# A change to a kernel

A Trainium2 kernel in Tile. Each change is traced through the code before it is run; then its result is given, and at the end why.

## The inputs

From the reference program:

~~~python
kernel_name = 'mk_gnn_preln_d1_gnn_r8_e49cb8'
_drawn_inputs = setup_inputs
def setup_inputs(seed: int=0):
    np.random.seed(seed)
    _w = jnp.asarray
    def _rec_inputs():
        import jax
        import jax.numpy as jnp
        _gk = jax.random.key(seed)
        x = -0.0003713 + 1 * jax.random.normal(jax.random.fold_in(_gk, 1), (6250, 256), jnp.float32)
        src = jax.random.randint(jax.random.fold_in(_gk, 2), (100000,), 0, 6250, jnp.int32)
        dst = jax.random.randint(jax.random.fold_in(_gk, 3), (100000,), 0, 6250, jnp.int32)
        _o = jnp.argsort(dst, stable=True)
        src = src[_o]
        dst = dst[_o]
        return (x, src, dst)
    x, src, dst = _rec_inputs()
    def _L0_gnn_setup():
        import jax, jax.numpy as jnp
        import numpy as np
        N = 6250
        E = 100000
        C = 256
        NOUT = 64
        NL = 4
        def _glorot(key, shape):
            fan_in, fan_out = (shape[-2], shape[-1])
            lim = np.sqrt(6.0 / (fan_in + fan_out)).astype(np.float32)
            return jax.random.uniform(key, shape, jnp.float32, -lim, lim)
        key = jax.random.key(seed)
        ks = jax.random.split(key, 16)
        inp = {'x': jax.random.normal(ks[0], (N, C), jnp.float32), 'src': jax.random.randint(ks[1], (E,), 0, N, jnp.int32), 'dst': jax.random.randint(ks[2], (E,), 0, N, jnp.int32), 'W1s': _glorot(ks[3], (NL - 1, C, C)), 'b1s': jax.random.normal(ks[4], (NL - 1, C), jnp.float32) * 0.01, 'W2s': _glorot(ks[5], (NL - 1, C, C)), 'b2s': jax.random.normal(ks[6], (NL - 1, C), jnp.float32) * 0.01, 'W3s': _glorot(ks[7], (NL - 1, C, C)), 'b3s': jax.random.normal(ks[8], (NL - 1, C), jnp.float32) * 0.01, 'cW1': _glorot(ks[9], (C, C)), 'cb1': jax.random.normal(ks[10], (C,), jnp.float32) * 0.01, 'cW2': _glorot(ks[11], (C, NOUT)), 'cb2': jax.random.normal(ks[12], (NOUT,), jnp.float32) * 0.01, 'cW3': _glorot(ks[13], (NOUT, C)), 'cb3': jax.random.normal(ks[14], (C,), jnp.float32) * 0.01}
        return inp
    _L0_gnn_all = _L0_gnn_setup()
    _L0_gnn_in = {k: v for k, v in _L0_gnn_all.items() if k in ('W1s', 'b1s', 'W2s', 'b2s', 'W3s', 'b3s', 'cW1', 'cb1', 'cW2', 'cb2', 'cW3', 'cb3')}
    del _L0_gnn_all
    return {'x': x, 'src': src, 'dst': dst, 'L0_gnn_W1s': _L0_gnn_in['W1s'], 'L0_gnn_b1s': _L0_gnn_in['b1s'], 'L0_gnn_W2s': _L0_gnn_in['W2s'], 'L0_gnn_b2s': _L0_gnn_in['b2s'], 'L0_gnn_W3s': _L0_gnn_in['W3s'], 'L0_gnn_b3s': _L0_gnn_in['b3s'], 'L0_gnn_cW1': _L0_gnn_in['cW1'], 'L0_gnn_cb1': _L0_gnn_in['cb1'], 'L0_gnn_cW2': _L0_gnn_in['cW2'], 'L0_gnn_cb2': _L0_gnn_in['cb2'], 'L0_gnn_cW3': _L0_gnn_in['cW3'], 'L0_gnn_cb3': _L0_gnn_in['cb3']}
def setup_inputs(seed=0):
    import zlib
    import numpy as np
    out = dict(_drawn_inputs(seed))
    spreads = {}
    factors = {'x': 36.531,
     'L0_gnn_b1s': 64.0,
     'L0_gnn_b2s': 39.015,
     'L0_gnn_b3s': 29.823,
     'L0_gnn_cb1': 200.0,
     'L0_gnn_cb2': 200.0,
     'L0_gnn_cb3': 200.0}
    for name, (base, spread) in spreads.items():
        noise = np.random.default_rng([zlib.crc32(name.encode()), seed]).standard_normal(out[name].shape)
        drawn = base * np.exp(spread * noise) if base else spread * noise
        out[name] = jnp.asarray(drawn.astype(out[name].dtype))
    for name, factor in factors.items():
        out[name] = (out[name] * factor).astype(out[name].dtype)
    return out
~~~

## The kernel

This version passes the check below. Parts that the changes do not touch are left out, as marked.

~~~python
from contextlib import ExitStack
import concourse.bass as bass
import concourse.tile as tile
from concourse import mybir
from concourse.masks import make_identity
from concourse._compat import with_exitstack
F32 = mybir.dt.float32
I32 = mybir.dt.int32
U8 = mybir.dt.uint8
F32R = mybir.dt.float32r
BF16 = mybir.dt.bfloat16
AF = mybir.ActivationFunctionType
OP = mybir.AluOpType
PSUM = bass.MemoryType.PSUM
DRAM = bass.MemoryType.DRAM
P = 128
# ... lines 17 to 36 left out
):
    nc = tc.nc
    N, C = x.shape
    (E,) = src.shape
    NLAYER = W1s.shape[0]
    NOUT = cW2.shape[1]
    EPS = 1e-5
    KC = C // P
# ... lines 45 to 67 left out
    lo = const.tile([P, NSLOT], F32, name="lo")
    off = const.tile([1, NSLOT], I32, name="off")
    slots = dram.tile([P * NSLOT, 1], I32, name="slots")
    tables = [dram.tile([N + 1, C], F32, name=f"table{l}") for l in range(NLAYER + 1)]
# ... lines 72 to 107 left out
    with tc.tile_pool(name="prep", bufs=1) as prep, tc.tile_pool(
        name="norm", bufs=2
    ) as norm, tc.tile_pool(
        name="prep_ps", bufs=2, space=PSUM
    ) as pps, tc.tile_pool(name="prep_ps1", bufs=1, space=PSUM) as pps1:
# ... lines 113 to 146 left out
        before = prep.tile([P, P], F32, name="before")
        nc.vector.tensor_scalar(before, before_i, 0.0, None, op0=OP.is_gt)
# ... lines 149 to 161 left out
        tiles = prep.tile([P, NB], F32, name="tiles")
# ... lines 163 to 169 left out
        nc.tensor.matmul(prior, before, cnt, start=True, stop=True)
# ... lines 171 to 197 left out
        slot = prep.tile([P, EC], I32, name="slot")
# ... lines 199 to 201 left out
        nc.vector.tensor_scalar(slot, slot, 7, None, op0=OP.arith_shift_right)
        addr = prep.tile([P, EC], I32, name="addr")
        nc.vector.scalar_tensor_tensor(addr, lane, float(NSLOT), slot, op0=OP.mult, op1=OP.add)
# ... lines 205 to 216 left out
        held = prep.tile([P, NSLOT], I32, name="held")
# ... lines 218 to 224 left out
        nc.vector.tensor_scalar(idx, held, 7, None, op0=OP.arith_shift_right)
# ... lines 226 to 229 left out
    def load_w(name, ap):
        k = ap.shape[0] // P
        w = wpool.tile([P, k, ap.shape[1]], F32, name=name)
        nc.scalar.dma_start(out=w, in_=ap.rearrange("(k p) n -> p k n", p=P))
        return w
# ... lines 235 to 247 left out
    for l in range(NLAYER):
        layers.append((
            load_w(f"w1_{l}", W1s[l]), load_b(f"b1_{l}", b1s[l]),
            load_w(f"w2_{l}", W2s[l]), load_b(f"b2_{l}", b2s[l]),
            load_w(f"w3_{l}", W3s[l]), load_bcast(f"b3_{l}", b3s[l]),
# ... lines 253 to 255 left out
    head = (load_w("cw1", cW1), load_b("cb1", cb1), load_w("cw2", cW2), load_b("cb2", cb2),
            cw3, load_bcast("cb3", cb3))
    work = ctx.enter_context(tc.tile_pool(name="work", bufs=2))
    gath = ctx.enter_context(tc.tile_pool(name="gath", bufs=24))
    hots = ctx.enter_context(tc.tile_pool(name="hots", bufs=AHEAD + 4))
    ps_e = ctx.enter_context(tc.tile_pool(name="ps_e", bufs=3, space=PSUM))
    ps_m = ctx.enter_context(tc.tile_pool(name="ps_m", bufs=5, space=PSUM))
    def aggregate(table):
        rows, hot, at = {}, {}, {}
# ... lines 265 to 272 left out
        with tc.manual_schedule(engines={mybir.EngineType.DVE}):
            for j in range(AHEAD):
                ready(j)
            for j in range(NTILE):
                if j % GR == 0:
                    _, at = nc.values_load_multi_w_load_instructions(
# ... lines 279 to 287 left out
    def dense(hin, k, w, b, m, width, name):
        mc = -(-m // P)
        mp = min(m, P)
        ht = work.tile([P, KC, GN * P], F32, name=name)
        for i in range(mc):
            ps = ps_m.tile([P, GN * P], F32, name="ps")
# ... lines 294 to 298 left out
    def mlp(weights, mid, table):
        w1, b1, w2, b2, w3, b3 = weights
        for t0, n in groups:
            width = n * P
            ht = work.tile([P, KC, GN * P], F32, name="ht")
            for c in range(KC):
                ps = ps_m.tile([P, GN * P], F32, name="ps")
# ... lines 306 to 309 left out
            h1 = dense(ht, KC, w1, b1, C, width, "h1")
            h2 = dense(h1, KC, w2, b2, mid, width, "h2")
            if table is None:
                xt = load_x(work, t0, n)
                nc.gpsimd.tensor_tensor(xt[:, :n, :], xt[:, :n, :],
                                        b3[:, None, :].to_broadcast([P, n, C]), OP.add)
                o = work.tile([P, GN, C], F32, name="o")
            for i in range(0, n, 2):
                m = min(2, n - i)
                ps = ps_m.tile([P, 2, C], F32, name="ps")
                for q in range(m):
                    cols = slice((i + q) * P, (i + q + 1) * P)
                    if table is None:
                        nc.tensor.matmul(ps[:, q, :], h2[:mid, 0, cols], w3, start=True, stop=True)
                    else:
                        for c in range(KC):
                            nc.tensor.matmul(ps[:, q, :], h2[:, c, cols], w3[:, c, :],
# ... lines 327 to 336 left out
    for l in range(NLAYER):
        aggregate(tables[l])
        mlp(layers[l], C, tables[l + 1])
    aggregate(tables[NLAYER])
# ... lines 341 to 362 left out
):
    nc = tc.nc
    N, C = x.shape
    (E,) = src.shape
    NLAYER = W1s.shape[0]
    NOUT = cW2.shape[1]
    EPS = 1e-5
    KC = C // P
# ... lines 371 to 377 left out
    assert NT <= STEP and STEP * GD <= 256
    W = 512
# ... lines 380 to 388 left out
    assert NT % CH == 0
# ... lines 390 to 394 left out
    assert NSUB < P and 96 <= FULL < P and FULL % 16 == 0 and 0 < REST <= EC - P
# ... lines 396 to 407 left out
    assert sorted(made) == sorted(place_of) and sum(gone[-3]) == panels[0][0] and gone[-2] == panels[-1] and all(n == gone[0][1] for _, n in gone[:-1]) and sorted(
# ... lines 409 to 411 left out
    left = [T * sum(n for _, n in gone[:q]) for q in range(NQ + 1)]
# ... lines 413 to 415 left out
    assert sorted(b for o in over for b in o) == sorted(own) and max(map(len, over)) == 4
# ... lines 417 to 421 left out
    ps_m = ctx.enter_context(tc.tile_pool(name="ps_m", bufs=2, space=PSUM))
# ... lines 423 to 429 left out
    late_ends = const.tile([P, NO, 2], I32, name="late")
    const.tile([P, 160], U8, name="align2")
    rel = const.tile([P, left[NQ] // T, len(ROUNDS), len(ROUNDS[0]), P // Q], BF16, name="rel")
    colf = const.tile([P, P], F32, name="colf")
    cols = const.tile([P, HW], BF16, name="cols")
    lanes = const.tile([P, P], BF16, name="lanes")
    eps = const.tile([P, 1], F32, name="eps")
    wrong = const.tile([P, 6], F32, name="wrong")
    one = const.tile([P, 1], F32, name="one")
    amiss = const.tile([1, 1], F32, name="amiss")
    tables = [dram.tile([N, C], F32, name=f"table{l}") for l in range(NLAYER + 1)]
    split_d = dram.tile([1, 2 * E], F32, name="split_d")
    ends_d = dram.tile([1, 2 * (E + P)], I32, name="ends_d")
    w31d = [dram.tile([P, (KC + 1) * C], F32, name=f"w31_{l}") for l in range(NLAYER)]
    mats = [dram.tile([P, NT // CH, n, CH * P], U8, name=f"mat{p}") for p, (_, n) in enumerate(stock)]
    def rows_io(ap, t0, n, sb, load, queue=nc.sync):
        done = []
        whole = n if t0 + n < NT or LAST == P else n - 1
        if whole:
            d = ap[t0 * P:(t0 + whole) * P, :].rearrange("(t p) c -> p t c", p=P)
            s = sb[:, :whole, :]
            done.append(queue.dma_start(out=s if load else d, in_=d if load else s))
        if whole < n:
            for r0, r1 in ((0, LAST // 16 * 16), (LAST // 16 * 16, LAST)):
                d = ap[(t0 + whole) * P + r0:(t0 + whole) * P + r1, :]
                s = sb[r0:r1, whole, :]
                done.append(queue.dma_start(out=s if load else d, in_=d if load else s))
        return done
    def load_w(name, ap, pool, queue, **kw):
        k = ap.shape[0] // P
        w = pool.tile([P, k, ap.shape[1]], F32, name=name, **kw)
        queue.dma_start(out=w, in_=ap.rearrange("(k p) n -> p k n", p=P))
        return w
    def load_biases():
        R = 3 * NLAYER + 2
        rows = clT.rearrange("p a q s -> p (a q s)").bitcast(F32)[:R, :C]
        nc.gpsimd.memset(rows, 0.0)
        def bring():
            r = 0
            for ap in (b1s, cb1, b2s, b3s, cb2):
                n, c = ap.shape if len(ap.shape) == 2 else (1, ap.shape[0])
                flat = ap if len(ap.shape) == 2 else ap.rearrange("(o c) -> o c", o=1)
                for c0 in range(0, max(c, P), c):
                    nc.sync.dma_start(out=rows[r:r + n, c0:c0 + c], in_=flat)
                r += n
        bias = const.tile([P, KC, R], F32, name="bias")
        def turn():
            ps = ps_m.tile([P, W], F32, name="ps")
            for k in range(KC):
                nc.tensor.transpose(ps[:, k * R:(k + 1) * R], rows[:, k * P:(k + 1) * P],
                                    ident[:R, :R])
            return lambda: nc.scalar.copy(bias, ps[:, :KC * R].rearrange("p (k r) -> p k r", k=KC))
        n = NLAYER + 1
        return bring, turn, ([bias[:, :, l] for l in range(n)],
                             [bias[:, :, n + l] for l in range(NLAYER)] + [bias[:, :, R - 1]],
# ... lines 485 to 503 stand in the diff
                nc.tensor.matmul(ps[:, :C], left, box["w1"][:, k, :], start=(k == 0),
                                 stop=(k == KC - 1))
            return lambda: nc.scalar.copy(box["w"][:, i, :], ps[:, :C])
        open_copies = []
        def shut():
            for f in open_copies:
# ... lines 510 to 524 stand in the diff
            if l == 0:
                turn()()
            open_copies.append(times(KC, l, box))
            yield
            shut()
            w1 = right_of(l + 1)
            nc.sync.dma_start(out=w31d[l], in_=box["w"].rearrange("p k c -> p (k c)"))
    paced, asks, pending = [], [], []
    def after(ins, reason, what=None):
        what = paced if what is None else what
        if what:
            tc.add_manual_dep(
                ins.ins, what[0],
                mybir.DependencyInfo(mybir.DependencyClass.Sync,
                                     mybir.DependencyReason.DATA),
                reason=reason,
            )
    def ask(n):
        for _ in range(min(n, len(asks))):
            to, e, at = asks.pop(0)
            got = nc.gpsimd.indirect_dma_start(
                out=to, out_offset=None, in_=e[:, :],
                in_offset=bass.IndirectOffsetOnAxis(ap=at, axis=1),
            )
            after(got, "edges are asked for a few at a time")
    def look(pool):
        FAR = 1 << 20
        FC = 8
        FR = EB // FC // 16 * 16
        FP = NSUB
        assert FR < FP and (EB - FR * FC) % (FP - FR) == 0 and (EB - FR * FC) // (FP - FR) <= FC
        firsts_i = pool.tile([P, FC], I32, name="firsts_i", bufs=1)
        nc.vector.memset(firsts_i, FAR)
        with nc.allow_non_contiguous_dma(reason="each tile's first destination"):
            for r0, r1, n in ((0, FR, FC), (FR, FP, (EB - FR * FC) // (FP - FR))):
                nc.sync.dma_start(out=firsts_i[r0:r1, :n], in_=bass.AP(
                    tensor=dst.tensor, offset=dst.offset + r0 * FC * P,
                    ap=[[n * P, r1 - r0], [P, n]]))
        lows = pool.tile([P, NSUB], F32, name="near", bufs=1)
        nc.gpsimd.iota(lows, pattern=[[64, NSUB]], base=0, channel_multiplier=0,
                       allow_small_or_imprecise_dtypes=True)
        halves = pool.tile([P, 3], I32, name="halves", bufs=1)
        nc.gpsimd.iota(halves[:, 0:1], pattern=[[0, 1]], base=0, channel_multiplier=1)
        place_i = pool.tile([P, NQ, PW], I32, name="near_i", bufs=1)
        for q, (b, _) in enumerate(gone):
            nc.gpsimd.iota(place_i[:, q, :], pattern=[[1, PW]], base=T * b, channel_multiplier=0)
        R = FULL + 1
        first_root = pool.tile([P, 1], F32, name="first_root", bufs=1)
        nc.vector.memset(first_root, 1.0)
        nc.scalar.activation(first_root, first_root, AF.Sqrt)
        run = pool.tile([P, EC + 1], I32, name="run", bufs=1)
        srcs = pool.tile([P, EC], I32, name="srcs", bufs=1)
        nc.vector.memset(run[96:], FAR)
        nc.gpsimd.memset(srcs[96:], 0)
        nc.vector.tensor_scalar(halves[:, 1:2], halves[:, 0:1], 1, None, op0=OP.arith_shift_right)
        nc.vector.tensor_scalar(halves[:, 2:3], halves[:, 0:1], 1, None, op0=OP.bitwise_and)
# ... lines 581 to 586 left out
        some = pool.tile([P, NQ, PW], F32, name="junk", bufs=1)
# ... lines 588 to 592 left out
        yield
        for e, to, m in ((dst, run, EC + 1), (src, srcs, EC)):
            nc.sync.dma_start(out=to[:FULL, :m], in_=bass.AP(tensor=e.tensor, offset=e.offset,
                                                              ap=[[EC, FULL], [1, m]]))
            nc.sync.dma_start(out=to[FULL:R, :REST],
                                in_=e[FULL * EC:E].rearrange("(o e) -> o e", o=1))
        yield
# ... lines 600 to 620 left out
        ps = ps_m.tile([P, W], F32, name="ps")
# ... lines 622 to 624 left out
        def store(to, of, rest):
            of = of.rearrange("p e t -> p (e t)")
            cut = 2 * FULL * EC
            nc.scalar.dma_start(out=to[0:1, :cut].rearrange("o (p x) -> (o p) x", p=FULL),
                                in_=of[:FULL])
            nc.scalar.dma_start(out=to[0:1, cut:cut + 2 * rest], in_=of[FULL:R, :2 * rest])
        chunk = pool.tile([P, EC], I32, name="chunk", bufs=1)
        split = pool.tile([P, EC, 2], F32, name="split", bufs=2)
        yield
        at = pool.tile([P, 1], F32, name="at_f", bufs=1)
# ... lines 635 to 643 left out
        yield
# ... lines 645 to 653 left out
        for q, (b, _) in enumerate(gone):
            nc.gpsimd.iota(place[:, q:q + 1], pattern=[[0, 1]], base=T * P * b,
                           channel_multiplier=P, allow_small_or_imprecise_dtypes=True)
        yield
# ... lines 658 to 674 left out
        yield
# ... lines 676 to 680 left out
        yield
# ... lines 682 to 684 left out
        yield
# ... lines 686 to 693 left out
        yield
        compare(9, GSUB + 1)
        sign(2)
        yield
# ... lines 698 to 706 left out
        assert sum(n for _, n in parts_of) == GSUB
# ... lines 708 to 716 left out
        yield
# ... lines 718 to 736 left out
        yield
        ps = ps_m.tile([P, W], F32, name="ps")
# ... lines 739 to 759 left out
        for q, (_, n) in enumerate(gone):
            asks.append((gds[:n * T, q].rearrange("p e t -> p (e t)"), ends_d,
                         from_i[:n * T, q:q + 1]))
        yield
        down = pool.tile([P, EC], BF16, name="junk", bufs=1)
        nc.vector.tensor_tensor(down[:R], run[:R, 1:EC + 1], run[:R, :EC], OP.is_lt)
        yield
        nc.vector.tensor_reduce(wrong[:R, 0:1], down[:R], axis=mybir.AxisListType.X, op=OP.max)
        yield
        def divided(i):
            q0, n = parts_of[i]
            w = taken.pop(i)
            for j, o in enumerate((cT, loT)):
                if j:
                    yield
                for k0 in range(0, n, 3):
                    m = min(3, n - k0)
                    ps = ps_m.tile([P, W], F32, name="ps")
# ... lines 778 to 787 left out
        yield from divided(0)
        windows(2)
        yield
# ... lines 791 to 801 left out
        nc.vector.tensor_scalar(rest, rest, float(P), None, op0=OP.is_gt)
        nc.vector.tensor_reduce(wrong[:, 5:6], rest, axis=mybir.AxisListType.XY, op=OP.max)
        yield
# ... lines 805 to 822 left out
        yield
        ask(len(asks) - NQ - parts_of[2][1])
        yield from divided(1)
        yield
# ... lines 827 to 835 left out
        yield
        ask(len(asks))
        yield from divided(2)
# ... lines 839 to 849 left out
        yield
        for t, o in ((fs, idx), (fd, rel)):
            ps = ps_m.tile([P, W], F32, name="ps")
            for q, (_, n) in enumerate(gone):
# ... lines 854 to 857 left out
        def places(ps=ps):
# ... lines 859 to 865 left out
        yield
    def verdict():
        bad = ps_m.tile([P, W], F32, name="ps")
# ... lines 869 to 873 left out
    def normed(pool, ps_t, ps_z):
# ... lines 875 to 879 left out
        assert nc.vector.BN_STATS_DIM == 6 and C % 4 == 0
# ... lines 881 to 911 left out
        def settle(s):
            while stds and stds[0][0] <= s:
                _, t0, m, std, both = stds.pop(0)
# ... lines 915 to 928 left out
        def turn(s):
            n = pairs[s][1]
            hs = h.pop(s)
            pt = ps_t.tile([P, W], F32, name="agg")
# ... lines 933 to 939 left out
        def times(s):
            n = pairs[s][1]
            t = ht.pop(s)
            zp[s] = ps_z.tile([P, W], F32, name="bp")
            for i in range(n):
                for c in range(KC):
                    mm = nc.tensor.matmul(zp[s][:, i * C:(i + 1) * C], t[:, c, i * P:(i + 1) * P],
                                          w1[:, c, :], start=(c == 0), stop=(c == KC - 1))
# ... lines 948 to 968 left out
                i0, n, k = four(s)
                nc.vector.tensor_tensor(XY[:, i0:i0 + n, C:], zs[k][:, :n, :],
                                        XY[:, i0:i0 + n, :C].bitcast(F32), OP.subtract)
        def keep(s):
            if four(s):
                i0, n, k = four(s)
                rows_io(tables[0], i0, n, zs[k], False)
        load(0, 0, HEAD)
        yield
        load(0, HEAD)
        w1 = load_w("w1_0", W1s[0], pool, nc.sync, bufs=1)
        load(G)
        load(2 * G)
        yield
        moments(0)
        yield
        settle(0)
        yield
        first_moments = ((1, 2), (3, 4), (5, 6))
        assert [k for ks in first_moments for k in ks] == [*range(1, len(first_moments) + LEAD)]
        for s in range(len(pairs) + 6):
            if s == 1:
                load(3 * G)
            if s <= len(first_moments):
                settle(s + LEAD)
            if s % (G // 2) == 0 and s and s * 2 + 3 * G < NT:
                load(s * 2 + 3 * G)
            for lag, f in ((4, out), (5, high), (0, scale), (2, turn), (3, times), (-LEAD, moments),
                           (5, low), (6, keep)):
                if f is moments and s < len(first_moments):
                    for k in first_moments[s]:
                        f(k)
                elif 0 <= s - lag < len(pairs) - 2 * (f is keep):
                    f(s - lag)
            if s >= len(first_moments):
                settle(s + LEAD - 1)
            yield
    with tc.manual_schedule():
        with tc.tile_pool(name="prep", bufs=2) as prep, tc.tile_pool(
            name="ps_t", bufs=2, space=PSUM
        ) as ps_t, tc.tile_pool(name="ps_z", bufs=3, space=PSUM) as ps_z:
            looked = look(prep)
            rows = normed(prep, ps_t, ps_z)
            next(rows)
            next(looked)
            next(rows)
            next(looked)
            make_identity(nc, ident)
            nc.vector.memset(eps, EPS)
            bring_biases, turn_biases, (b1, b2, b3) = load_biases()
            ahead_w = fused(prep, [W3s[l] for l in range(NLAYER)],
                            [W1s[l + 1] for l in range(NLAYER - 1)] + [cW1], bring_biases, turn_biases, b3)
            next(rows)
            next(looked)
            next(rows)
            for t, pattern in ((cols, [[1, NT], [STEP, GD]]), (lanes, [[1, P]]), (colf, [[1, P]])):
# ... lines 1025 to 1041 stand in the diff
            for _ in range(8):
                nc.tensor.matmul(still, XY[:, 1, :P], XY[:, 0, :], start=True, stop=True)
        work = ctx.enter_context(tc.tile_pool(name="work", bufs=1, reuse_waits="tile"))
        mat, counts = {}, {}
        weights = {}
        def load_weights(l):
            w2 = load_w("w2", W2s[l] if l < NLAYER else cW2, work, nc.sync)
            if l < NLAYER:
                w3 = work.tile([P, KC + 1, C], F32, name="w3")
                nc.sync.dma_start(out=w3.rearrange("p k c -> p (k c)"), in_=w31d[l])
            else:
                w3 = spare[:, C:2 * C]
                for h in range(2):
                    nc.sync.dma_start(out=w3[h * NOUT:(h + 1) * NOUT, :], in_=cW3)
                row = spare[:, 2 * C:3 * C]
                nc.sync.dma_start(out=row, in_=bass.AP(tensor=cb3.tensor, offset=cb3.offset,
                                                       ap=[[0, P], [1, C]]))
                w3 = (w3, row)
            weights[l] = w2, w3
        batches = [(s, q0) for b in made for s in (2 * b, 2 * b + 1)
                   for q0 in range(0, GSUB, BATCH)]
        hot = {}
        pairs = {}
        def pair(hots, k):
            if k < len(batches):
                s = batches[k][0]
                pairs[s] = hots.tile([P, 2, GSUB, 2], BF16, name="pairs", bufs=3)
                nc.scalar.copy(pairs[s], clT[:, :, :, s - S0, None].to_broadcast([P, 2, GSUB, 2]))
        def one_hot(o, values, which, n):
            shape = [P, BATCH, n // 2, 2]
            nc.vector.tensor_tensor(
                o.rearrange("p q (n t) -> p q n t", t=2),
                values.rearrange("p (n t) -> p n t", t=2)[:, None, :, :].to_broadcast(shape),
                which[:, :, None, :].to_broadcast(shape), OP.is_equal)
        def low_hot(hots, k):
            if k < len(batches):
                s, q0 = batches[k]
                lo = hots.tile([P, BATCH, P], BF16, name="lo", bufs=2)
                one_hot(lo, lanes, pairs[s][:, 1, q0:q0 + BATCH, :], P)
                hot[k] = [lo]
        def high_hot(hots, k):
            if k < len(batches):
                s, q0 = batches[k]
                hi = hots.tile([P, BATCH, HW], BF16, name="hi", bufs=2)
                one_hot(hi, cols, pairs[s][:, 0, q0:q0 + BATCH, :], HW)
                hot[k].append(hi)
        def build(hots, ats, ps_b):
            each = GSUB // BATCH
            pair(hots, 0)
            for k in range(2):
                low_hot(hots, k)
                high_hot(hots, k)
            step = 0
            for k, (s, q0) in enumerate(batches):
                b, half = divmod(s, 2)
                if half == 0 and q0 == 0:
                    at = counts[b] = ats.tile([P, NT, P], U8, name="at", bufs=3)
# ... lines 1099 to 1101 left out
                for q in range(0, BATCH, 2):
                    bp = ps_b.tile([P, W], F32, name="bp")
# ... lines 1104 to 1124 left out
                    yield
        CHUNKS = [0, 1, 3, 4, 5, 6, 2]
        assert 4 // panels[0][1] == 1 and sorted(CHUNKS) == [*range(NT // CH)]
# ... lines 1128 to 1135 left out
            at = pool.tile([P, 4, CH * P], U8, name="at", bufs=bufs)
# ... lines 1137 to 1140 left out
        due, jobs, now, free = [], [], [0], [0]
        def later(n, fn):
            due.append((now[0] + n, fn))
        def job(first, last, fn):
            jobs.append((now[0] + first, now[0] + last, fn))
        queue, lock = [], [0]
        def step(visit):
# ... lines 1148 to 1152 left out
            if now[0] < max(first, free[0]) or not (visit or last <= now[0] or rush):
                return
            g["steps"].pop(0)()
            lock[0] = now[0] + (1 if g["hurry"] else 2)
            free[0] = now[0] + (2 if g["hurry"] or rush else 3 if g["brisk"] else 4)
            g["since"] = now[0]
            if g["steps"]:
                g["first"], g["last"] = now[0] + g["far"], now[0] + g["far"] + (0 if g["brisk"] else SPAN)
            else:
                queue.pop(0)
        def tick(layer):
            now[0] += 1
            run = [f for t, f in due if t <= now[0]]
            due[:] = [(t, f) for t, f in due if t > now[0]]
# ... lines 1167 to 1169 left out
            for task in list(jobs):
                first, last, fn = task
                if max(first, lock[0]) <= now[0] and (visit or last <= now[0]):
# ... lines 1173 to 1177 left out
        held = set()
# ... lines 1179 to 1186 left out
        def reload(l, j):
            if (l, j) in used and (l, j) in kept and l < NLAYER:
                wanted.append((l, j))
                bring()
        def bring():
            while wanted:
                l, j = wanted[0]
                if lent[0] < BACK:
                    z, of = work.tile([P, 1, C], F32, name="back", bufs=BACK), 0
# ... lines 1196 to 1212 left out
        def bring_inputs(b0, n):
            assert layers[NLAYER].sent == len(layers[NLAYER].order)
            assert layers[NLAYER].done == layers[NLAYER].n
            inputs[b0] = [gath.tile([P, C], F32, name="rows") for _ in range(n)]
            for i, t in enumerate(inputs[b0]):
                rows_io(x, b0 + i, 1, t[:, None, :], True)
            def biased():
                for t in inputs[b0]:
                    nc.vector.tensor_tensor(t, t, weights[NLAYER][1][1], OP.add)
            later(2, biased)
        def mlp(l, b0, n, h1, hurry, far, brisk=False):
            w = n * P
            end = l == NLAYER
# ... lines 1226 to 1229 left out
            h2 = []
            def bank():
                return (ps_a.tile([P, W], F32, name="agg") if end and hurry else
                        ps_m.tile([P, W], F32, name="ps"))
            def second(i):
                if i == 0:
                    h2.append(work.tile([P, KC, W], F32, name="h2"))
                ps = bank()
                if twin:
                    v = w // 2
                    for c in range(KC):
                        for h in range(2):
                            mm = nc.tensor.matmul(ps[h * mp:(h + 1) * mp, :v], weights[l][0][:, c, :],
                                                  h1[:, c, h * v:(h + 1) * v], start=(c == 0),
                                                  stop=(c == KC - 1))
                        passed(v * FULL32, mm)
                    later(soon, lambda: nc.scalar.activation(
                        h2[0][:, 0, :v], ps[:, :v], AF.Relu, bias=b2[l][:2 * mp, i:i + 1]))
                    return
                for c in range(KC):
                    mm = nc.tensor.matmul(ps[:mp, :w], weights[l][0][:, c, i * P:i * P + mp],
                                          h1[:, c, :w], start=(c == 0), stop=(c == KC - 1))
                    passed(w * FULL32, mm)
                later(soon, lambda: nc.scalar.activation(h2[0][:mp, i, :w], ps[:mp, :w], AF.Relu,
                                                         bias=b2[l][:mp, i:i + 1]))
            def halves():
                m, w3 = n // 2, weights[l][1]
                pss = [bank() for _ in range(2)]
                for q in range(m):
                    for h, ps in enumerate(pss):
                        k = slice(h * mp, (h + 1) * mp)
                        mm = nc.tensor.matmul(ps[:, q * C:(q + 1) * C],
                                              h2[0][k, 0, q * P:(q + 1) * P], w3[0][k, :],
# ... lines 1263 to 1274 left out
            def given_out(i, m, ps):
                w3 = weights[l][1]
                if b0 in inputs:
                    xs = inputs[b0][i:i + m]
                else:
                    xt = asked_for[i]
                    xs = [xt[:, :m, :]]
                    nc.vector.tensor_tensor(xt[:, :m, :], xt[:, :m, :],
                                            w3[1][:, None, :].to_broadcast([P, m, C]), OP.add)
# ... lines 1284 to 1292 left out
                z = work.tile([P, 2, C], F32, name="zz", bufs=3)
                later(soon, lambda: nc.vector.tensor_tensor(z[:, :m, :], v, xs[0], OP.add))
                later(soon + 1, lambda: rows_io(out, b0 + i, m, z, False))
            def third(i):
                m = min(2, n - i)
                w3 = weights[l][1]
                ps = bank()
                for q in range(m):
                    nodes = slice((i + q) * P, (i + q + 1) * P)
                    o = ps[:, q * C:(q + 1) * C]
                    if end:
                        mm = nc.tensor.matmul(o, h2[0][:mp, 0, nodes], w3[0][:mp, :], start=True, stop=True)
                    else:
                        for c in range(KC):
                            mm = nc.tensor.matmul(o, h2[0][:, c, nodes], w3[:, c, :],
# ... lines 1308 to 1313 left out
                z = work.tile([P, 2, C], F32, name="zz", bufs=3)
                later(soon, lambda: nc.vector.tensor_tensor(
                    z[:, :m, :], v, w3[:, KC:, :].to_broadcast([P, m, C]), OP.add))
                def store():
# ... lines 1318 to 1325 left out
                    if sum(1 for k, _ in kept if k == l) == NT:
# ... lines 1327 to 1347 left out
            queue.append(dict(steps=[seconds, thirds], since=now[0], first=now[0] + wait,
                              last=now[0] + wait + (0 if hurry or brisk else SPAN),
                              far=2 if hurry else far, hurry=hurry, brisk=brisk))
        class Gathered:
            def __init__(self, l):
                self.l, self.sent, self.done = l, 0, 0
# ... lines 1354 to 1363 left out
                self.alone = {b + i for b, n, i, _ in self.blocks}
# ... lines 1365 to 1369 left out
                for g, rounds in self.visits:
# ... lines 1371 to 1375 left out
                    assert len(used_at) == own[b] + len(new)
                    self.order += [(g, k) for k in sorted(used_at, key=lambda k: (used_at[k], k))]
                    self.upto.append(len(self.order))
            def meets(self):
                if self.first is None or self.done == self.n or now[0] < self.rest:
                    return False
                return now[0] >= ends[self.l] + LATE[self.l] or clock[0] >= self.first + (
                    self.upto[self.done + 1] - self.upto[1]) * self.pace
# ... lines 1384 to 1393 left out
            def flow(self):
                if self.first is not None:
                    self.send(int((clock[0] - self.first + self.lead) / self.pace) + 1)
            def send(self, upto):
                while self.sent < min(upto, len(self.order)):
                    g, k = self.order[self.sent]
                    which = over_of[self.blocks[g][0] + self.blocks[g][2]]
                    if k == T:
                        t = gath.tile([P, C], F32, name="over", bufs=2)
                        self.shared[which] = t
                        at = late_ends[:, which, 1:2]
                    else:
                        if self.l == 0 and k == ROUNDS[0][0]:
                            self.ask_over(g)
                            self.ask_over(min(g + 1, len(self.blocks) - 1))
                        t = gath.tile([P, C], F32, name="rows")
                        self.rows[g, k] = t
                        o = self.blocks[g][3] + k
                        at = idx[:, o:o + 1]
                    got = nc.gpsimd.indirect_dma_start(
                        out=t, out_offset=None, in_=tables[self.l][:, :],
                        in_offset=bass.IndirectOffsetOnAxis(ap=at, axis=0),
                    )
                    after(got, "rows are asked for evenly over a layer")
                    self.sent += 1
            def advance(self):
# ... lines 1420 to 1422 left out
                while self.meets():
                    self.send(self.upto[self.done + 1])
# ... lines 1425 to 1433 left out
            def one_hots(self, v):
# ... lines 1435 to 1449 left out
                self.hot = work.tile(shape, F32, name="hot")
# ... lines 1451 to 1455 left out
            def add(self):
                v = self.done
                g, rounds = self.visits[v]
                b, n, i, _ = self.blocks[g]
# ... lines 1460 to 1474 left out
                self.done += 1
                if self.done < self.n:
                    later(4, lambda v=self.done: self.one_hots(v))
                if end:
# ... lines 1479 to 1484 left out
                    self.rest = now[0] + 4
            def finish(self, b, n, g, sums):
                u = work.tile([P, C], F32, name="u", bufs=2)
# ... lines 1488 to 1501 left out
            def closed(self, b, n, g):
                if g % 2 or g == n - 1:
                    us, self.us = self.us, []
                    def turn():
                        if g < 2:
                            self.h1 = work.tile([P, KC, W], F32, name="h1", bufs=2)
                        turned(self.l, us, self.h1, g)
                        if g == n - 1:
                            mlp(self.l, b, n, self.h1, b == gone[-1][0], far, brisk)
# ... lines 1511 to 1521 left out
        def turned(l, us, h1, g):
            pt = ps_m.tile([P, KC, 2 * P], F32, name="ps")
# ... lines 1524 to 1528 left out
            for c in range(KC):
                nc.scalar.activation(h1[:, c, (g + 1 - len(us)) * P:(g + 1) * P],
# ... lines 1531 to 1533 left out
        tails = [7] + [panels[-1][1] + gone[-1][1]] * (NLAYER - 1) + [panels[-1][1]]
# ... lines 1535 to 1539 left out
        pieces = [(b,) for b in nodes[:-2]] + [tuple(nodes[-2:])]
# ... lines 1541 to 1544 left out
        runs = [(0, bs) for bs in pieces] + [(l, p) for l in range(1, NLAYER + 1) for p in order[l]]
        units = [(0, None, None) for _ in range(PRE)] + [
# ... lines 1547 to 1550 left out
        sums = ps_g.tile([P, W], F32, name="sums")
        nc.vector.tensor_copy(sums[:, C:C + P], colf)
        MARGIN = 6.0
        TAIL = [16.0] + [-5.0] * (NLAYER - 1) + [8.0]
        LATE = [-8] + [10] * (NLAYER - 1) + [-5]
# ... lines 1556 to 1558 left out
        ends = [sum(1 for k, *_ in units if k <= l) for l in range(NLAYER + 1)]
        layers = [Gathered(l) for l in range(NLAYER + 1)]
        ready, ring = [PRE], {}
        def open_one(l):
            g = layers[max(l - 1, 0)]
            return g if g.done < g.n else layers[l]
        def work_of(l):
            t = (len(nodes) if l == 0 else
                 sum(stock[p][1] for p in order[l]) - slim.get(l, 0)) * NT * W * COLS
            t += len(layers[l].blocks) * (len(ROUNDS) * VISIT + TURN)
            for k, n in ((l, NT - tails[l]), (l - 1, tails[l - 1])):
                mid = NOUT if k == NLAYER else C
# ... lines 1571 to 1581 left out
        def prepare(u):
            while ready[0] < min(u, len(units)):
# ... lines 1584 to 1586 left out
                a = rings.tile([P, W], F32R, name="a")
# ... lines 1588 to 1590 left out
                if l == 0:
                    for i, b in enumerate(p):
                        assert made.index(b) < built[0] // GSUB
# ... lines 1594 to 1613 left out
        def product_by_node(l, bs, ps_a, us, beside):
            begun.setdefault(l, clock[0])
            aggs = [ps_a.tile([P, W], F32, name="agg") for _ in bs]
            for j0, m in solo_parts if l else node_parts[pieces.index(bs)]:
                at = now[0]
                tick(open_one(l))
                open_one(l).advance()
                if beside is not None:
                    goal = min(goals[at - PRE], built[0] + 3)
                    while built[0] < goal and free_of(built[0] // GSUB - 3):
                        next(beside)
# ... lines 1625 to 1627 left out
                for j in range(j0, j0 + m):
                    assert l == 0 or (l, j) in fresh
                    for i, agg in enumerate(aggs):
                        d = (i * m + j - j0) * P
                        mm = nc.tensor.matmul(agg, a[:, d:d + P], XY[:, j, :], start=(j == 0),
                                              stop=(j == NT - 1))
                        passed(W * COLS, mm)
                    if l == 0 and bs == pieces[-1]:
                        seen(l, j)
            def halves():
                for u, agg in zip(us, aggs):
                    nc.scalar.copy(u, agg[:, :C])
            def whole():
                for u, agg in zip(us, aggs):
                    nc.vector.tensor_tensor(u, u, agg[:, C:], OP.add)
# ... lines 1643 to 1649 left out
        def product_of_team(b0, n, ps_a, beside, hurry):
            us, h1 = [], []
            def turn(i, two):
                if not hurry and not h1 and held:
                    job(1, 1, lambda: turn(i, two))
                    return
                if not h1:
                    if not hurry:
                        held.add(b0)
                    h1.append(work.tile([P, KC, W], F32, name="h1", bufs=2) if hurry else
                              ats.tile([P, KC, W], F32, name="h1", bufs=1))
                turned(0, two, h1[0], i)
                if i == n - 1:
                    mlp(0, b0, n, h1[0], hurry, FAR)
            for i in range(n):
                us.append(spare[:, i * C:(i + 1) * C] if hurry else
                          ats.tile([P, C], F32, name="un", bufs=4))
                if not hurry:
                    product_by_node(0, (b0 + i,), ps_a, us[i:], beside)
                elif i == n - 1:
                    product_by_node(0, pieces[-1], ps_a, us, beside)
                if i % 2 or i == n - 1:
                    two = us[i - i % 2:i + 1]
                    if hurry:
                        def soon(i=i, two=two):
                            if now[0] < lock[0] or sum(len(g["steps"]) == 2 for g in queue) > 1:
# ... lines 1676 to 1681 left out
        def product(l, p, ps_a):
            b0, n = stock[p]
            if n == 1:
                k = solos[l][::-1].index(b0)
                u = alone[l, b0] = late.tile([P, C], F32, name="us", bufs=1) if (
                    k == 1) else spare[:, 3 * (k // 2) * C:(3 * (k // 2) + 1) * C]
                return product_by_node(l, (b0,), ps_a, [u], None)
            last = len(panels) - 1
            if p == last:
                b0, n = b0 + slim.get(l, 0), n - slim.get(l, 0)
            w = n * P
            begun.setdefault(l, clock[0])
            agg = [ps_a.tile([P, W], F32, name="agg") for _ in range(KC)]
            for at, j in enumerate(c * CH + i for c in CHUNKS for i in range(CH)):
                u = now[0]
                tick(open_one(l))
                open_one(l).advance()
                if l == NLAYER and p == last and at == NT - 3:
                    bring_inputs(b0, n)
                prepare(u + 1 + AHEAD + 2)
                a = ring.pop(u)
                assert (l, j) in fresh, (l, j, now[0], ends[l - 1], [k for k in range(NT) if (l, k) not in fresh], len(queue), layers[l - 1].done)
                for c in range(KC):
                    for half in range(2):
                        o = half * C + c * P
                        mm = nc.tensor.matmul(agg[c][:, :w], XY[:, j, o:o + P], a[:, :w],
                                              start=(at == 0 and half == 0),
                                              stop=(at == NT - 1 and half == 1))
                    passed(2 * w * COLS, mm)
                if p == last:
                    seen(l, j)
            h1 = work.tile([P, KC, W], F32, name="h1", bufs=2)
            hurry = p == last
            for c in range(KC):
                if hurry and c:
                    nc.vector.tensor_scalar(h1[:, c, :w], agg[c][:, :w], b1[l][:, c:c + 1], 0.0,
                                            op0=OP.add, op1=OP.max)
                else:
                    nc.scalar.activation(h1[:, c, :w], agg[c][:, :w], AF.Relu,
                                         bias=b1[l][:, c:c + 1])
            mlp(l, b0, n, h1, hurry, FAR)
        load_weights(0)
        total = GSUB * len(made)
        steps = sum(map(len, node_parts))
        g0, u1 = GSUB + EARLY, steps - len(node_parts[-1]) - AHEAD - 1
        goals = [min(g0 + (total - g0) * u // u1, total) for u in range(1, steps + 1)]
        goals = [g - g % 2 for g in goals]
        built = [0]
        late = None
        ahead = ctx.enter_context(tc.tile_pool(name="ahead", bufs=1, reuse_waits="tile"))
        with tc.tile_pool(name="hots", bufs=1, reuse_waits="tile") as hots, tc.tile_pool(
            name="ats", bufs=1
        , reuse_waits="tile") as ats, tc.tile_pool(name="rings", bufs=AHEAD + 2, reuse_waits="tile") as rings, tc.tile_pool(
            name="gath", bufs=22
        , reuse_waits="tile") as gath, tc.tile_pool(
            name="ps_a", bufs=2, space=PSUM, reuse_waits="tile"
        ) as ps_a, tc.tile_pool(name="ps_b", bufs=3, space=PSUM, reuse_waits="tile") as ps_b:
            begun = {0: clock[0]}
            rings.tile([P, 192], U8, name="align", bufs=1)
            layers[0].begin()
# ... lines 1742 to 1748 stand in the diff
                for _ in range(2):
# ... lines 1750 to 1755 stand in the diff
            assert next(beside, None) is None and built[0] == total
        chunks = ctx.enter_context(tc.tile_pool(name="chunks", bufs=1, reuse_waits="tile"))
        late = ctx.enter_context(tc.tile_pool(name="late", bufs=1, reuse_waits="tile"))
        rings = ctx.enter_context(tc.tile_pool(name="rings2", bufs=AHEAD + 5, reuse_waits="tile"))
        gath = ctx.enter_context(tc.tile_pool(name="gath2", bufs=27, reuse_waits="tile"))
        ps_a = ctx.enter_context(tc.tile_pool(name="ps_a2", bufs=4, space=PSUM, reuse_waits="tile"))
        for l in range(1, NLAYER + 1):
            for p in order[l]:
                product(l, p, ps_a)
        while due or jobs or queue:
            tick(layers[NLAYER])
            layers[NLAYER].advance()
@with_exitstack
def kernel_body(
    ctx: ExitStack,
    tc: tile.TileContext,
    x: bass.AP,
    src: bass.AP,
    dst: bass.AP,
    W1s: bass.AP,
    b1s: bass.AP,
    W2s: bass.AP,
    b2s: bass.AP,
    W3s: bass.AP,
    b3s: bass.AP,
    cW1: bass.AP,
    cb1: bass.AP,
    cW2: bass.AP,
    cb2: bass.AP,
    cW3: bass.AP,
    cb3: bass.AP,
    out: bass.AP,
):
    nc = tc.nc
    keep = ctx.enter_context(tc.tile_pool(name="keep", bufs=1))
    good = keep.tile([1, 1], I32, name="good")
    rest = (x, src, dst, W1s, b1s, W2s, b2s, W3s, b3s, cW1, cb1, cW2, cb2, cW3, cb3, out)
    sorted_edges(tc, good, *rest)
    done = nc.values_load(good[0:1, 0:1], min_val=0, max_val=1)
    with tc.If(done == 0):
        any_edges(tc, *rest)
_INS = ['x', 'src', 'dst', 'L0_gnn_W1s', 'L0_gnn_b1s', 'L0_gnn_W2s', 'L0_gnn_b2s', 'L0_gnn_W3s',
        'L0_gnn_b3s', 'L0_gnn_cW1', 'L0_gnn_cb1', 'L0_gnn_cW2', 'L0_gnn_cb2', 'L0_gnn_cW3',
        'L0_gnn_cb3']
_OUT = ((6250, 256), 'float32')
def kernel(**inputs):
    import numpy as _np
    import concourse.bacc as _bacc
    from concourse.bass_utils import run_bass_kernel_spmd as _run
    nc = _bacc.Bacc("TRN2", target_bir_lowering=False, num_devices=1)
    arrays, args = {}, []
    for name in _INS:
        a = _np.ascontiguousarray(inputs[name])
        arrays[f"in_{name}_dram"] = a
        args.append(nc.dram_tensor(f"in_{name}_dram", a.shape, mybir.dt.from_np(a.dtype), kind="ExternalInput").ap())
    shape, dtype = _OUT
    args.append(nc.dram_tensor("out_0_dram", shape, mybir.dt.from_np(_np.dtype(dtype)), kind="ExternalOutput").ap())
# ... lines 1813 to 1816 left out
~~~

## The check

Each version is built for the chip and then run in the instruction-level simulator with its race detector on. The run must end, and the outputs must be finite and agree with the reference within bounds. A version can fail by a data race, a semaphore race, a deadlock, NaN or inf, wrong values, a read of memory that it has not written, or a refusal by the build. The simulator fills memory that was never written with NaN and refuses most reads of bytes that still belong to an earlier tile. Tile gives a tile its slot at its first write; tiles of one tag take their slots in the order in which the code first writes them, while other ready work may be reordered; a deadlock over slots is found when the kernel is built. The race detector takes semaphore waits and drains, with what follows from them, as order. Queue order serves between TensorE's matmuls and transposes, except in the row-tile case below; on another engine it does not order a compute instruction's write after an earlier compute instruction's read, whatever the distance. It also counts as data races, when nothing orders them, two engines on one PSUM bank and 32-partition quadrant, reads included; two matmuls from different row tiles of one tiling mode into one bank and quadrant; and two Pool instructions in which different Q7 cores both read or both write the same 16 partitions, the cores being counted from each operand's start partition. A wait on an engine's compute instruction covers its earlier compute instructions. Most reads of SBUF or PSUM bytes last written under another tensor's name are refused, padding included.

## Change 1, to the kernel above

~~~diff
--- before.py
+++ after.py
@@ -485,19 +485,20 @@
                              [bias[:, :, n + NLAYER + l] for l in range(NLAYER)])
     def fused(pool, w3_aps, w1_aps, bring, turn, b3):
         def left_of(l):
-            return load_w("w3", w3_aps[l], pool, nc.sync, bufs=1) if l < NLAYER else None
+            return load_w("w3", w3_aps[l], pool, nc.sync, bufs=1) if l < NLAYER - 1 else None
         def right_of(l):
-            return load_w("w1n", w1_aps[l], pool, nc.sync, bufs=1) if l < NLAYER else None
+            return load_w("w1n", w1_aps[l], pool, nc.sync, bufs=1) if l < NLAYER - 1 else None
         w3, w1 = left_of(0), right_of(0)
         bring()
         yield
+        bank = [lambda: ps_m.tile([P, W], F32, name="ps")]
         def turn_w3(k, box):
-            ps = ps_m.tile([P, W], F32, name="ps")
+            ps = bank[0]()
             for i in range(KC):
                 nc.tensor.transpose(ps[:, i * P:(i + 1) * P], box["w3"][:, i, k * P:(k + 1) * P], ident)
             return lambda: nc.scalar.copy(box["w3t"][:, k, :], ps[:, :C])
         def times(i, l, box):
-            ps = ps_m.tile([P, W], F32, name="ps")
+            ps = bank[0]()
             for k in range(KC):
                 left = (box["w3t"][:, k, i * P:(i + 1) * P] if i < KC else
                         b3[l][:, k:k + 1].to_broadcast([P, P]))
@@ -510,15 +511,25 @@
                 f()
             open_copies.clear()
         for l in range(NLAYER):
-            box = dict(w3=w3, w1=w1)
-            box["w3t"] = pool.tile([P, KC, C], F32, name="w3t", bufs=1)
+            if l == NLAYER - 1:
+                a, b, c, bank[0] = yield "room"
+                w3, w1 = a[:, :, :C], a[:, :, C:]
+                for to, ap in ((w3, w3_aps[l]), (w1, w1_aps[l])):
+                    nc.sync.dma_start(out=to, in_=ap.rearrange("(k p) n -> p k n", p=P))
+                box = dict(w3=w3, w1=w1, w3t=b[:, :, :C])
+                room = c.rearrange("p k w -> p (k w)")[:, :(KC + 1) * C].rearrange(
+                    "p (k c) -> p k c", c=C)
+            else:
+                box = dict(w3=w3, w1=w1)
+                box["w3t"] = pool.tile([P, KC, C], F32, name="w3t", bufs=1)
             yield
             shut()
             open_copies.extend(turn_w3(k, box) for k in range(KC))
             yield
             shut()
             w3 = left_of(l + 1)
-            box["w"] = pool.tile([P, KC + 1, C], F32, name="w31", bufs=1)
+            box["w"] = room if l == NLAYER - 1 else pool.tile([P, KC + 1, C], F32, name="w31",
+                                                               bufs=1)
             open_copies.extend(times(i, l, box) for i in range(KC))
             yield
             shut()
@@ -1025,17 +1036,17 @@
                 nc.gpsimd.iota(t, pattern=pattern, base=0, channel_multiplier=0,
                                allow_small_or_imprecise_dtypes=True)
             STAGES = (0, 1, 5, 6, 7, 8, 9, 10, 11, 14, 15, 16, 17, 18, 19, 20, 21, 22, 23, 24, 25)
+            room_asked = False
             for i in range(len(range(0, NT, 2)) + 6):
-                if i == 5 or i >= 10:
-                    next(ahead_w, None)
+                if (i == 5 or i >= 10) and not room_asked:
+                    room_asked = next(ahead_w) == "room"
                 next(rows)
                 ask(2)
                 if i in STAGES:
                     next(looked, None)
             for _ in rows:
                 pass
-            for _ in ahead_w:
-                pass
+            assert room_asked
             for _ in looked:
                 pass
             still = ps_t.tile([P, W], F32, name="agg")
@@ -1742,7 +1753,11 @@
             layers[0].send(8)
             beside = build(hots, ats, ps_b)
             still = ps_m.tile([P, W], F32, name="ps")
+            ahead_w.send((*(work.tile([P, KC, W], F32, name=n, bufs=b) for n, b in (
+                ("h1", 2), ("h1", 2), ("h2", 1))), lambda: ps_a.tile([P, W], F32, name="agg")))
             while now[0] < PRE:
+                if now[0] >= 4:
+                    next(ahead_w, None)
                 for _ in range(2):
                     next(beside)
                     built[0] += 1
@@ -1750,6 +1765,7 @@
                     nc.tensor.matmul(still, XY[:, 1, :P], XY[:, 0, :], start=True, stop=True)
                 tick(layers[0])
                 layers[0].advance()
+            assert next(ahead_w, "done") == "done"
             later(1, lambda: later(2, lambda bad=verdict(): judge(bad)))
             for team in teams:
                 product_of_team(*team, ps_a, beside, team == teams[-1])
~~~

### Trace

**Step 1. The diff, in order.**
- Hunk 1: `left_of` and `right_of` load only for `l < NLAYER - 1`. `bank` is a one-element list whose entry makes the PSUM tile. `turn_w3` and `times` take their bank from it instead of from `ps_m` directly.
- Hunk 2: for the last layer, `yield "room"` receives three work tiles and a bank maker. `w3` and `w1` are the two halves of `a`, `w3t` is part of `b`, and `room` (the result) is part of `c`. Other layers keep the `prep` tags "w3t" and "w31".
- Hunk 3: the prep loop stops advancing `ahead_w` once "room" comes back. The draining loop becomes `assert room_asked`.
- Hunk 4: `send` passes tiles of tags "h1", "h1", "h2" of `work` and "agg" of `ps_a`. The PRE loop advances the generator from `now[0] >= 4`, and an assert demands that it has ended.

**Step 2. Sizes.** `W1s` has NL-1 = 3 layers, so NLAYER = 3. C = 256, KC = 2, W = 512, N = 6250, NT = 49. The prep loop runs 25 + 6 = 31 trips, i = 0..30.

**Step 3. Does the generator reach "room" in prep?**
- There is one yield after `bring()` (i = 5), then four per layer: after `w3t`, after the transposes, after the two products, and after the bias product.
- Layer 0 takes i = 10..13 and layer 1 takes i = 14..17.
- At i = 18 the generator runs `shut()`, sets `w1 = right_of(2)` to None, stores `w31d[1]` and yields "room".
- The comparison gives True, and later trips short-circuit. The bare `next(ahead_w)` never meets exhaustion, and `assert room_asked` holds.

**Step 4. Are layers 0 and 1 still complete?** At l = 0, `left_of(1)` and `right_of(1)` still load, since 1 < 2. At l = 1 both give None, and those Nones are overwritten from `a` before any use. The bias `turn()()` stays at l = 0, so `b3[2]` is filled in const tile `bias` well before layer 2. `open_copies` is empty at the "room" yield, because `shut()` ran just before it, so no copy into a `prep` tile is left for after that pool closes.

**Step 5. What does `send` do?** The generator is suspended at `yield "room"`, so a non-None send is legal.
- `a` is [128, 2, 512], so `a[:, :, :C]` and `a[:, :, C:]` are both [128, 2, 256]. The DMA source `(k p) n -> p k n` of a [256, 256] matrix has the same shape. `w1_aps[2]` is `cW1`, also [256, 256].
- `c` flattens to 1024 columns. The first 768 become [128, 3, 256], which is contiguous, so the closing `p k c -> p (k c)` is a plain merge to 768, matching `w31d[2]` of (KC+1)*C = 768.
- Execution stops at the ordinary `yield` that follows.

**Step 6. How many advances remain?**
- First advance: two transposing groups.
- Second: `shut()` and two products.
- Third: `shut()` and the bias product.
- Fourth: `shut()`, the store of `w31d[2]`, and the end.

The assert's own `next` can serve as the fourth, so the loop must give at least three. If each `tick` adds one from 0, that means PRE >= 7. PRE's definition is left out. The loop advances `beside` twice per trip. Each `b` takes 2 * GSUB / 2 = GSUB advances, and `compare(9, GSUB + 1)` makes GSUB at least 9. A block averages 100000/49 = 2041 edges, about 16 groups of 128. `goals` starts from GSUB + EARLY, and `product_by_node` comes right after the loop. A PRE of 8 or more is what this geometry suggests, but it is not shown. This is a residual risk, not a finding.

**Step 7. Are there enough PSUM slots?** `ps_a` has `bufs=2`.
- Transposes: agg 0 in slot 0, agg 1 in slot 1. `shut()` copies both out before the two products are issued, and copies those before the bias product.
- At most two are live, and each third writer is traced after the copy that frees its slot.
- The other printed users of "agg" of `ps_a`, `product_by_node`, `product` and the hurried last-layer `bank()`, come after the loop. `still` keeps one `ps_m` slot, as before, and no new tile competes there.

Bank use is unchanged: ps_m 2, ps_a 2, ps_b 3, and the `sums` bank.

**Step 8. Could the two "h1" slots deadlock?**
- `a` is first written by the DMA in `send`, and `b` by the first `shut()` copy. `w3t` is last read at the second advance, and the `w1` half of `a` at the third, around now = 6.
- A third "h1" written earlier in program order would block. Its makers are a hurried team and `product` (both after the loop) and `Gathered.closed` through its `turn`, which needs completed visits to a pair of blocks. `one_hots` for the next visit is itself put four ticks later.
- Nothing printed lets two blocks complete by tick 6. The visit schedule is left out.
- "h2" is written only in `second`, which needs a finished h1 and its product. `c` is released by the store in the fourth advance, at the latest in the assert, before `product_of_team`.

**Step 9. Is every byte that is read written under its own name?** `turn_w3(k)` writes `w3t[:, k, :]` for k = 0, 1, all 256 columns. `times` reads exactly those, plus the DMA-filled `w1` and, for the bias product, columns of `b3[l]`. The store reads `room` rows 0, 1, 2, written by `times(0)`, `times(1)` and `times(KC)`. The unused tails of `b` and `c` are never read.

**Step 10. Are the operands legal?** TensorE writes PSUM, ScalarE copies PSUM to SBUF in fp32, and both DMA ends are SBUF or DRAM. The 256 fp32 output columns fit a 2 KiB bank. Each product begins with `start=(k == 0)`, which per the Trainium skill's PSUM page clears the written-bits of the bank in the quadrants written, so stale bits from earlier `ps_t`/`ps_z` tiles do no harm. Two copies reading one bank while transposes fill another do not collide, since collisions are per bank and quadrant.

**Step 11. Ordering and memory.** `work` may lie over former `prep` bytes. The DMA into `a` is a first write of a tracked tile, the same kind as `load_weights(0)` into "w2", so it gets waits on the earlier owners. All of these lie behind it in program order, and no cycle forms. The skill's DMA page says a DMA reading what an earlier DMA wrote needs its completion semaphore. The reader of `w31d[2]` is `load_weights(2)`, a tracked DRAM-tile read. Its call is left out, but the `load_weights(0)` form precedes this phase only for layer 0, and `w31d[2]` is written before any layer-0 product. The tags keep the same shapes and bufs, so `work` does not grow.

**Step 12. Late binding.** The lambda reads `ps_a` when called. All calls occur before `ps_a` is rebound to "ps_a2", because the assert ends the generator inside the block. `ident` is still needed here; its declaration is left out, but `make_identity` fills it outside any `prep.tile` shown and `fused` names it from the outer scope.

**Step 13. Weighing.** No printed line shows a fault. The riskiest new access is the borrowing of both "h1" slots and both "agg" banks. It is closed by `assert next(ahead_w, "done") == "done"` standing before `product_of_team`. What remains is the unseen PRE, where a value below 7 would trip that assert, and an unexpectedly early h1 from `Gathered`. A pass is forecast.

Verdict before the run: it passes the check (chance of passing: 88 in 100).

### Result

The version passed the check.

## Why change 1 passed

A near version deadlocked:

~~~text
DeadlockException: Deadlock detected!
Tile ps_1316 (needed by I-1317, InstMatmult from kernel.py::497) is waiting for a slot of tag 'ps' (without tag= or offset=, a tile's tag is its name) of pool 'ps_m' (bufs=2); all of that tag's slots are held by ps_1152, ps_1313.
Tile lo_1329 (needed by I-1330, InstTensorTensor from kernel.py::1082) is waiting for a slot of tag 'lo' (without tag= or offset=, a tile's tag is its name) of pool 'hots' (bufs=2); all of that tag's slots are held by lo_1293, lo_1307.
If the tiles on a line above must be live at the same time, raise bufs= for their tag or give some of them another tag.
  line 1828, in kernel: with tile.TileContext(nc) as tc:
~~~

From that version to this one:

~~~diff
--- before.py
+++ after.py
@@ -492,11 +492,12 @@
         bring()
         yield
+        bank = [lambda: ps_m.tile([P, W], F32, name="ps")]
         def turn_w3(k, box):
-            ps = ps_m.tile([P, W], F32, name="ps")
+            ps = bank[0]()
             for i in range(KC):
                 nc.tensor.transpose(ps[:, i * P:(i + 1) * P], box["w3"][:, i, k * P:(k + 1) * P], ident)
             return lambda: nc.scalar.copy(box["w3t"][:, k, :], ps[:, :C])
         def times(i, l, box):
-            ps = ps_m.tile([P, W], F32, name="ps")
+            ps = bank[0]()
             for k in range(KC):
                 left = (box["w3t"][:, k, i * P:(i + 1) * P] if i < KC else
@@ -512,5 +513,5 @@
         for l in range(NLAYER):
             if l == NLAYER - 1:
-                a, b, c = yield "room"
+                a, b, c, bank[0] = yield "room"
                 w3, w1 = a[:, :, :C], a[:, :, C:]
                 for to, ap in ((w3, w3_aps[l]), (w1, w1_aps[l])):
@@ -1752,7 +1753,7 @@
             layers[0].send(8)
             beside = build(hots, ats, ps_b)
-            still = ps_a.tile([P, W], F32, name="agg")
-            ahead_w.send(tuple(work.tile([P, KC, W], F32, name=n, bufs=b) for n, b in (
-                ("h1", 2), ("h1", 2), ("h2", 1))))
+            still = ps_m.tile([P, W], F32, name="ps")
+            ahead_w.send((*(work.tile([P, KC, W], F32, name=n, bufs=b) for n, b in (
+                ("h1", 2), ("h1", 2), ("h2", 1))), lambda: ps_a.tile([P, W], F32, name="agg")))
             while now[0] < PRE:
                 if now[0] >= 4:
~~~

The risky place is `open_copies.extend(turn_w3(k, box) for k in range(KC))`: both transposing groups are issued before `shut()` copies either bank out, and under `tc.manual_schedule()` these ScalarE copies stand behind the ones `build` issues in between, whose matmuls stand behind the transposes on TensorE, so two slots must be free at once. The products need the same.

In the near version these banks came from `ps_m`, with `bufs=2`. The message shows the result: the matmul instruction of the transpose (`kernel.py::497`) needs ps_1316 while ps_1152 and ps_1313 hold both slots. ps_1313 is likely the k = 0 bank, whose copy stands behind the waiting k = 1 transposes. ps_1152 is an older `ps_m` tile still live. Its maker is not named. It cannot be `still`, which that version took from `ps_a`; it is likely a prep bank with a later reader, such as the one kept by `def places(ps=ps)`. The wait for lo_1329 likely follows, since TensorE work that would free the lo tiles is stuck too.

The passing version sends `lambda: ps_a.tile([P, W], F32, name="agg")` into `bank[0]` and moves `still` to `ps_m`. Both "agg" slots are then free for the last layer until `product_of_team`, and each `shut()` precedes the next pair. The deciding rule, that a tile waits when all slots of its tag are held, comes from the message.

On a chip. No chip run of this version is shown, and a pass in the simulator leaves that open.

The trace in hindsight. The forecast was right. Step 7 decided it: two "agg" slots, at most two live, copies traced before each next writer. It named `still` as a holder of one `ps_m` slot but did not see the older tile (ps_1152 in the near version) that is also live there, so it counted the slots without finding why `ps_a` was needed. Step 6 rested on the unprinted PRE and on a guess about GSUB, step 8 on the left-out visit schedule, and step 12 on the unprinted `ident`. The pass settles the first two: the generator ended by the assert, and no "h1" writer closed a cycle. A third "agg" user in the phase is ruled out as a deadlock as well.

To carry over. When deferred work that opens several PSUM tiles before copying any out is moved to a later phase, count the tiles of that tag already live there, with those captured by closures for a later reader, and check that enough slots remain for the whole group.
